# A change to a kernel

A Trainium2 kernel in raw Bass. Each change is traced through the code before it is run; then its result is given, and at the end why.

## The inputs

The reference program's inputs, by name, type and shape:

~~~text
x: float32 [4, 256, 256]
fside_BxS2xS2_0: float32 [4, 256, 256]
ctx_1024: float32 [4, 256, 128]
L0_attn_w_kv_a: float32 [256, 320]
L0_attn_q_a_gamma: float32 [192]
L0_attn_w_qb: float32 [192, 3072]
L0_attn_kv_a_gamma: float32 [64]
L0_attn_w_kvb: float32 [64, 4096]
L0_attn_w_o: float32 [2048, 256]
L0_ffn_router_w: float32 [32, 256]
L0_ffn_e_bias: float32 [32]
L0_ffn_W_gate: float32 [32, 256, 128]
L0_ffn_W_up: float32 [32, 256, 128]
L0_ffn_W_down: float32 [32, 128, 256]
L0_ffn_shared_gate: float32 [256, 256]
L0_ffn_shared_up: float32 [256, 256]
L0_ffn_shared_down: float32 [256, 256]
~~~

## The kernel

This version passes the check below. Parts that the changes do not touch are left out, as marked.

~~~python
from contextlib import ExitStack
import concourse.bass as bass
from concourse import mybir
ALU = mybir.AluOpType
ACT = mybir.ActivationFunctionType
AX = mybir.AxisListType
F32 = mybir.dt.float32
BF16 = mybir.dt.bfloat16
U32 = mybir.dt.uint32
P = 128
B, S, D = 4, 256, 256
NT = B * S // P
NJ = S // P
KD = D // P
NH, DN, DR, DV, QL, KL = 16, 128, 64, 128, 192, 64
DQK = KL + DR
HC = 4
GH = 4
NHU = B * NH
E, TOPK, NG, TKG = 32, 4, 8, 3
EG = E // NG
CAP = 40
SLOTS = E * CAP
NS = SLOTS // P
XG = 4
NG_E = E // XG
XR = 64
I = 128
WE = 2 * KD * I + D
SM_SCALE = 1.0 / float(DN + DR) ** 0.5
EPS_LN, EPS_RMS, EPS_Q, QMAX = 1e-5, 1e-6, 1e-6, 127.0
ROUND = 12582912.0
NOSLOT = 4096.0
BANK_S, BANK_PT, BANK_O, BANK_Q, BANK_W = 0, 2, 3, 4, 5
NBANK = 8
PT_DVE = 0
NW = NBANK - BANK_W
C_ID, C_MASK, C_TRI, C_COS, C_SIN, C_I32, C_I8, C_SLOT0 = 0, 128, 256, 384, 512, 640, 672, 680
NCONST = 712
SLOTS_A, SLOTS_B, SLOTS_C = 9, 10, 5
NHOME = SLOTS_A + SLOTS_B + SLOTS_C
CROSS_AND_ROUTE = (
    ("x_stats", 0), ("x_norm", 2), ("x_T", 4), ("x_smooth", 2), ("x_scale", 1), ("x_back", 4), ("x_qscale", 1),
    ("x_round", 2), ("x_qT", 4), ("x_mm", 3), ("x_tanh", 1), ("x_gate", 1), ("x_smooth2", 2), ("x_scale2", 1),
    ("x_back2", 4), ("x_qscale2", 1), ("x_round2", 2), ("x_qT2", 4), ("x_mm2", 3), ("r_stats", 0), ("r_norm", 2),
    ("r_T", 4), ("r_logit", 3), ("r_groups", 1), ("r_best", 1), ("r_choose", 1), ("r_weights", 1), ("r_pos", 4),
    ("r_slots", 1)) + tuple((f"scatter{i}", 4) for i in range(NJ * TOPK))
def plan():
    places = [[] for _ in range(4 * NHU + 200)]
    steps = [("setup",), ("ln1_stats", 0), ("ln1_norm", 0), ("hT", 0), ("hT", 1), ("fused", 0), ("fused", 1),
             ("prepT", 0), ("latents", 0), ("prepT", 1), ("latents", 1), ("latT", 0), ("prepM", 0),
             ("prepT", 2), ("latT", 1), ("prepT", 3), ("prepT", 4), ("prepM", 1), ("prepT", 5), ("prepT", 6),
             ("prepM", 2), ("prepT", 7), ("ln1_stats", 1), ("ln1_norm", 1), ("prepM", 3)]
    for p, at in ((4, 0), (5, 3), (6, 9), (7, 13)):
        places[at].append(("prepT", 2 * p))
        places[at + 1].append(("prepT", 2 * p + 1))
        places[at + 3].append(("prepM", p))
    for b, at in ((1, 6), (2, 36), (3, 50)):
        if b > 1:
            places[at - 4].append(("ln1_stats", b))
            places[at - 2].append(("ln1_norm", b))
        for t in (2 * b, 2 * b + 1):
            for kind, gap in (("hT", 0), ("fused", 2), ("latents", 5), ("latT", 8)):
                places[at + gap].append((kind, t))
            at += 5
    units = [(NJ * b + j, c) for b in range(B) for c in range(NH // HC) for j in range(NJ)]
    ahead = 3
    for u in units[:ahead]:
        steps += [("q",) + u, ("rope",) + u, ("qT",) + u]
    for b in range(B):
        at = 4 * (NH * (b + 1) + 3) + 2 if b < B - 1 else 4 * NHU
        places[at].append(("y", 2 * b))
        places[at + 2].append(("y_add", 2 * b))
        places[at + 4].append(("y", 2 * b + 1))
        places[at + 5].append(("y_add", 2 * b + 1))
        at += 2
        at += 4
        for kind, gap in CROSS_AND_ROUTE:
            at += gap if b < B - 1 else min(gap, 2)
            places[at].append(("scatter", b, int(kind[-1])) if kind[:-1] == "scatter" else (kind, b))
        places[4 * (NH * b + (15 if b else 2)) + 3].append(("wx", b))
    places[4 * 5 + 1].append(("rwT",))
    for i in range(3):
        places[4 * (6 + i) + 1].append(("shT", i))
    steps += [("attention",)]
    for hn in range(NHU):
        steps.append(("scores", hn))
        steps += places[4 * hn]
        if hn >= 2:
            steps.append(("probsT", hn - 2))
        steps += places[4 * hn + 1]
        u = hn // 2 + ahead
        if u < len(units) and hn % 2 == 0:
            steps.append(("q",) + units[u])
        steps += places[4 * hn + 2]
        if u < len(units) and hn % 2 == 0:
            steps.append(("rope",) + units[u])
        if hn >= 4 and hn % 2 == 0:
            steps.append(("pv", hn // 2 - 2))
        steps += places[4 * hn + 3]
        if u < len(units) and hn % 2 == 1:
            steps.append(("qT",) + units[u])
    steps += [("probsT", NHU - 2), ("pv", NHU // 2 - 2), ("probsT", NHU - 1), ("pv", NHU // 2 - 1), ("tail",)]
    fill = [(f"s{i}", bb) for bb in range(B - 1) for i in range(2)]
    at = 0
    for i, place in enumerate(places[4 * NHU:]):
        steps += place
        at += 1
        if i > 20 and i % 7 == 0 and fill:
            steps.append(fill.pop(0))
    assert not fill
    steps += [("s0", B - 1), ("s1", B - 1)]
    steps += [("xpT", i) for i in range(NS // 2)]
    for g in range(NG_E + 2):
        if g < NG_E:
            steps.append(("gate_up", g))
        if 0 < g <= NG_E:
            steps.append(("hidT", g - 1))
        if g > 1:
            steps.append(("down", g - 2))
    for t in range(NT):
        steps.append(("combine", t))
    return steps
ITEMS = {
    "hT": [("hT", 1)], "fused": [("fused", 1)], "latT": [("latT", 1)],
    "prepT": [("prepT", 1)], "prepM": [("prepM", 1)],
    "q": [("q", 1)], "qT": [("qT", 1)], "y": [("y", 1)],
    "wx": [("fsT", 1), ("cxT", 1)], "rwT": [("rwT", 1)], "shT": [("shT", 1)],
    "x_T": [("xT", 1)], "x_back": [("xs", 1), ("ws", 1)], "x_qT": [("xqT", 1), ("xb", 1)],
    "x_mm": [("h1", 1)], "x_back2": [("as", 1)], "x_qT2": [("aqT", 1), ("wb", 1)], "x_mm2": [("h2", 1)],
    "r_T": [("h3T", 1)], "r_logit": [("logit", 1)], "r_pos": [("pos", 1)],
    "s0": [("sg", 1), ("su", 1)], "s1": [("sd", 1)],
    "xpT": [("xpT", 1)], "gate_up": [("gu", 1)], "hidT": [("hidT", 1)], "down": [("dn", 1)],
}
class Ring:
    def __init__(self, steps):
        self.at = {}
        filled, emptied, n = [0] * NBANK, [0] * NBANK, 0
        ring = list(range(NBANK))
        self.before_attention = None
        for step in steps:
            if step[0] == "attention":
                self.before_attention = list(emptied)
                ring = list(range(BANK_W, NBANK))
            elif step[0] == "tail":
                ring = list(range(NBANK))
            for name, empties in ITEMS.get(step[0], []):
                if name in ("q", "qT"):
                    k = BANK_Q
                else:
                    k = ring[n % len(ring)]
                    n += 1
                self.at[(name,) + step[1:]] = (k, emptied[k], filled[k] + 1, emptied[k] + empties)
                filled[k] += 1
                emptied[k] += empties
def decoder_layer(nc, x, fside, ctx_w, w_kv_a, q_gamma, w_qb, kv_gamma, w_kvb, w_o, router_w, e_bias,
                  w_gate, w_up, w_down, sh_gate, sh_up, sh_down, consts, out):
    steps = plan()
    ring = Ring(steps)
    xp_dram = nc.dram_tensor("expert_rows", (SLOTS, D), F32, kind="Internal").ap()
    y_dram = nc.dram_tensor("expert_out", (E * XR, D), F32, kind="Internal").ap()
    with ExitStack() as stack:
        def sb(name, shape, dt=F32):
            return stack.enter_context(nc.sbuf_tensor(name, shape, dt))
        def sem(name):
            return stack.enter_context(nc.semaphore(name))
        psum = stack.enter_context(nc.psum_tensor("psum", [P, NBANK, 512], F32))
# ... lines 168 to 179 left out
        bias_e = sb("e_bias", [P, E])
        w_mo = sb("w_folded_out", [P, NH // 2, D])
        fs = sb("fside", [P, B, 2, D])
        cx = sb("ctx", [P, B, 2, I])
        rwT = sb("router_wT", [P, KD, E])
        shT = sb("shared_wT", [P, 3, KD, D])
        reg_a = sb("region_a", [P, 6912])
        reg_b = sb("region_b", [P, 8192])
# ... lines 188 to 193 left out
        qT = reg_b[:, 4096:6144].rearrange("p (c h t) -> p c h t", c=2, h=HC)
        wf0 = reg_c[:, 0:2048].rearrange("p (h m) -> p h m", h=NH)
        wf1 = reg_c[0:64, 2048:4096].rearrange("p (h m) -> p h m", h=NH)
        oT = reg_g[:, :].rearrange("p (b i t) -> p b i t", b=2, i=NH // 2)
        xpT = reg_g[:, 0:KD * (SLOTS + XR - CAP)].rearrange("p (k s) -> p k s", k=KD)
# ... lines 199 to 204 left out
        def home(e):
            s = e % NHOME
            if s < SLOTS_A:
                r, o = reg_a, s * WE
            elif s < SLOTS_A + SLOTS_B:
                r, o = reg_b, (s - SLOTS_A) * WE
            else:
                r, o = reg_c, (s - SLOTS_A - SLOTS_B) * WE
            return r[:, o:o + WE]
        def gate_up_of(e):
            return home(e)[:, 0:2 * KD * I].rearrange("p (k m) -> p k m", k=KD)
        def down_of(e):
            return home(e)[:, 2 * KD * I:WE]
# ... lines 218 to 221 left out
        probsT = reg_t[:, 1152:2688].rearrange("p (u q) -> p u q", u=4)
# ... lines 223 to 261 left out
        h3T = sb("h_moeT", [P, B, KD, S])
# ... lines 263 to 291 left out
        sg = {n: sem(n) for n in names}
# ... lines 293 to 296 left out
        def c_(o, n):
            return cst[:, o:o + n]
        ident = c_(C_ID, P)
        def bank(item):
            return psum[:, ring.at[item][0], :]
        def wait_empty(eng, item):
            k, before, _, _ = ring.at[item]
            if before:
                eng.wait_ge(bank_emptied[k], before)
        def wait_filled(eng, item):
            k, _, filled, _ = ring.at[item]
            eng.wait_ge(bank_filled[k], filled)
        def wait_emptied(eng, item):
            k, _, _, after = ring.at[item]
            eng.wait_ge(bank_emptied[k], after)
        def fills(ins, item):
            ins.then_inc(bank_filled[ring.at[item][0]], 1)
        def empties(ins, item):
            ins.then_inc(bank_emptied[ring.at[item][0]], 1)
        step_no = {}
        for step in steps:
# ... lines 318 to 320 left out
        def nth(*step):
            return step_no[step][1]
        q_order = [step for step in steps if step[0] == "qT"]
        @block.sync
        def _(sp):
            def load_expert(e):
                s = ld_experts[e // XG]
                w = gate_up_of(e)
                sp.dma_start(w[:, :, 0:I], w_gate[e].rearrange("(k p) i -> p k i", p=P)).then_inc(s, 16)
                sp.dma_start(w[:, :, I:], w_up[e].rearrange("(k p) i -> p k i", p=P)).then_inc(s, 16)
                sp.dma_start(down_of(e), w_down[e]).then_inc(s, 16)
# ... lines 332 to 369 left out
            for e in range(SLOTS_A + SLOTS_B, NHOME):
                load_expert(e)
            sp.wait_ge(sg["scores_ready"], NHU)
            for e in range(SLOTS_A + 5, SLOTS_A + 8):
                load_expert(e)
            for b in range(B):
                sp.wait_ge(scattered[b], 16 * NJ * TOPK)
            for i in range(NS // 2):
                sp.dma_start(rows[:, 2 * i:2 * i + 2, :],
# ... lines 379 to 381 left out
            def store_outputs(i):
                wait_emptied(sp, ("dn", i))
                sp.dma_start(yv[:, 2 * i:2 * i + 2, :], ybuf[:, i % 3, :].rearrange("p (i d) -> p i d", i=2)
                             ).then_inc(y_stored[i], 16)
            for e in range(NHOME, E):
                if (e - NHOME) % XG == 0:
                    wait_filled(sp, ("dn", (e - NHOME) // XG))
                load_expert(e)
                if (e - NHOME) % XG == XG - 1:
# ... lines 391 to 399 left out
        def _(pe):
            def mm(out_, lhsT, rhs, first=True, last=True):
                return nc.tensor.matmul(out_, lhsT, rhs, start=first, stop=last)
            def mm_halves(out_, lhsT, rhs, first=True, last=True):
                h = P // 2
                mm(out_[0:h], lhsT[:, 0:h], rhs, first, last)
                return mm(out_[h:P], lhsT[:, h:P], rhs, first, last)
            def turn(out_, in_, idn=None):
                return nc.tensor.transpose(out_, in_, ident if idn is None else idn)
            def bf(item):
                return bank(item).bitcast(BF16)
            for step in steps:
# ... lines 412 to 438 left out
                elif kind == "prepT":
                    h, = a
                    if h % (NH // 2) == 0:
                        pe.wait_ge(ld_fold[h // (NH // 2)], 16 * 4)
                    wait_empty(pe, step)
                    turn(bank(step)[:, 0:P], wq0[:, h, :])
# ... lines 445 to 459 left out
                elif kind == "q":
# ... lines 461 to 469 left out
                    fills(mm(bank(step), qn1[:, t, :], wf1[:, HC * c:HC * (c + 1), :], False, True), step)
                elif kind == "qT":
                    u = nth(*step)
                    pe.wait_ge(sg["rope_added"], u + 1)
# ... lines 474 to 481 left out
                elif kind == "scores":
                    hn, = a
                    b, n = hn // NH, hn % NH
                    if n == 0:
                        for j in range(NJ):
                            wait_emptied(pe, ("latT", NJ * b + j))
                    if n % HC == 0:
                        for j in range(NJ):
                            wait_emptied(pe, ("qT", NJ * b + j, n // HC))
                    if hn >= 2:
                        pe.wait_ge(sg["exp_done"], hn - 1)
                    o = psum[:, BANK_S + hn % 2, :]
                    q = qT[:, (hn // HC) % 2, n % HC, :]
                    mm(o[:, 0:P], id_bf[:], mask_bf[:], True, False)
                    mm(o[0:64, 0:64], q[:, 0:64], kT[:, b, 0:64], False, True)
                    mm(o[64:P, 0:P], q[:, 64:P], kT[:, b, 0:P], False, True)
                    mm(o[:, P:3 * P], q[:, P:2 * P], kT[:, b, :], True, False)
                    mm(o[:, 2 * P:3 * P], id_bf[:], mask_bf[:], False, True).then_inc(sg["scores_ready"], 1)
                elif kind == "probsT":
                    hn, = a
                    pe.wait_ge(sg["probs_normed"], hn + 1)
# ... lines 503 to 506 left out
                    last.then_inc(sg["probsT_done"], 1)
                elif kind == "pv":
                    pr, = a
                    b = pr // (NH // 2)
                    pe.wait_ge(sg["probsT_copied"], 2 * pr + 2)
                    if pr % 2 == 0 and pr:
                        pe.wait_ge(sg["heads_copied"], pr // 2)
                    c0 = (pr % 2) * S
                    for i in range(2):
                        mm(ps_o[i * KL:(i + 1) * KL, c0:c0 + S], kv[:, 2 * b, 0:KL],
                           probsT[:, (2 * pr + i) % 4, 0:2 * P], True, False)
                    for i in range(2):
                        last = mm(ps_o[i * KL:(i + 1) * KL, c0 + P:c0 + S], kv[:, 2 * b + 1, 0:KL],
                                  probsT[:, (2 * pr + i) % 4, 2 * P:3 * P], False, True)
                    last.then_inc(sg["heads_done"], 1)
                elif kind == "tail":
                    pe.wait_ge(sg["exp_done"], NHU)
                    pe.wait_ge(sg["probsT_copied"], NHU)
                    pe.wait_ge(sg["heads_copied"], NHU // GH)
                elif kind == "y":
                    t, = a
                    pe.wait_ge(sg["heads_copied"], (NH // GH) * (t // NJ + 1))
                    wait_empty(pe, step)
                    for i in range(NH // 2):
                        last = mm(bank(step)[:, 0:D], oT[:, (t // NJ) % 2, i, (t % 2) * P:(t % 2 + 1) * P], w_mo[:, i, :], i == 0, i == NH // 2 - 1)
                    fills(last, step)
                elif kind == "wx":
                    b, = a
                    item = ("fsT", b)
                    if b == 0:
                        pe.wait_ge(ld["fs"], 16)
                        pe.wait_ge(ld["cx"], 16)
                    wait_empty(pe, item)
                    for k in range(KD):
                        for o in range(2):
                            last = turn(bank(item)[:, k * 256 + o * P:k * 256 + (o + 1) * P],
                                        fs[:, b, o, k * P:(k + 1) * P])
                    fills(last, item)
                    item = ("cxT", b)
                    wait_empty(pe, item)
                    for o in range(2):
                        last = turn(bank(item)[:, o * P:(o + 1) * P], cx[:, b, o, :])
                    fills(last, item)
                elif kind == "rwT":
# ... lines 551 to 554 left out
                    fills(last, step)
                elif kind == "shT":
                    i, = a
                    if i == 0:
# ... lines 559 to 564 left out
                    fills(last, step)
                elif kind == "x_T":
                    b, = a
                    item = ("xT", b)
# ... lines 569 to 574 left out
                    fills(last, item)
                elif kind == "x_back":
                    b, = a
                    for item, src in ((("xs", b), xsT), (("ws", b), wsT)):
                        if item[0] == "xs":
                            wait_emptied(pe, ("xT", b))
                        else:
                            pe.wait_ge(sg["scaledT_w"], b + 1)
                        wait_empty(pe, item)
# ... lines 584 to 626 left out
                elif kind == "x_qT2":
# ... lines 628 to 640 left out
                    fills(last, item)
                elif kind == "x_mm2":
                    b, = a
                    item = ("h2", b)
# ... lines 645 to 647 left out
                    for j in range(NJ):
                        last = mm(bank(item)[:, j * 256:(j + 1) * 256], f[:, j * P:(j + 1) * P], f[:, 256:512])
                    fills(last, item)
                elif kind == "r_T":
                    b, = a
                    item = ("h3T", b)
                    pe.wait_ge(sg["h_ready"], nth("r_stats", b) + 1)
                    wait_empty(pe, item)
# ... lines 656 to 659 left out
                    fills(last, item)
                elif kind == "r_logit":
                    b, = a
                    item = ("logit", b)
                    wait_emptied(pe, ("rwT",))
                    wait_emptied(pe, ("h3T", b))
                    wait_empty(pe, item)
                    for j in range(NJ):
                        for k in range(KD):
                            last = mm_halves(bank(item)[:, j * E:(j + 1) * E], h3T[:, b, k, j * P:(j + 1) * P],
                                      rwT[:, k, :], k == 0, k == KD - 1)
                    fills(last, item)
                elif kind == "r_pos":
                    b, = a
                    item = ("pos", b)
                    pe.wait_ge(sg["chosen_ready"], b + 1)
                    wait_empty(pe, item)
                    for j in range(NJ):
                        t = NJ * b + j
                        last = mm(bank(item)[:, j * E:(j + 1) * E], tri_bf[:], chosen[:, t, :], True, t == 0)
                        for tt in range(t):
                            last = mm(bank(item)[:, j * E:(j + 1) * E], ones_bf[:], chosen[:, tt, :],
                                      False, tt == t - 1)
                    fills(last, item)
                elif kind == "s0":
                    b, = a
                    for i, name in enumerate(("sg", "su")):
                        item = (name, b)
                        wait_emptied(pe, ("shT", i))
                        wait_emptied(pe, ("h3T", b))
                        wait_empty(pe, item)
                        for oh_ in range(2):
                            for k in range(KD):
                                last = mm(bank(item)[:, oh_ * 256:(oh_ + 1) * 256],
                                          shT[:, i, k, oh_ * P:(oh_ + 1) * P], h3T[:, b, k, :], k == 0, k == KD - 1)
                        fills(last, item)
                elif kind == "s1":
                    b, = a
                    item = ("sd", b)
                    wait_emptied(pe, ("shT", 2))
                    wait_emptied(pe, ("su", b))
                    wait_empty(pe, item)
                    for j in range(NJ):
                        for k in range(2):
                            last = mm(bank(item)[:, j * 256:(j + 1) * 256], act_s[:, b % 2, k, j * P:(j + 1) * P],
                                      shT[:, 2, k, :], k == 0, k == 1)
                    fills(last, item)
                elif kind == "xpT":
                    i, = a
                    pe.wait_ge(ld_rows[i], 16)
                    wait_empty(pe, step)
                    for k in range(KD):
                        for s in range(2):
                            last = turn(bank(step)[:, k * 256 + s * P:k * 256 + (s + 1) * P],
                                        rows[:, 2 * i + s, k * P:(k + 1) * P])
                    fills(last, step)
                elif kind == "gate_up":
                    g, = a
                    item = ("gu", g)
                    pe.wait_ge(ld_experts[g], 16 * 3 * XG)
                    for i in range((g * XG * CAP) // 256, min(-(-((g + 1) * XG * CAP + XR - CAP) // 256), NS // 2)):
                        wait_emptied(pe, ("xpT", i))
                    if g == 0:
                        pe.wait_ge(sg["padding_ready"], 1)
                    wait_empty(pe, item)
                    for pair in range(XG // 2):
                        for k in range(KD):
                            for side in range(2):
                                e = g * XG + 2 * pair + side
                                last = mm(bank(item)[side * XR:(side + 1) * XR, pair * 256:(pair + 1) * 256],
                                          xpT[:, k, e * CAP:e * CAP + XR], gate_up_of(e)[:, k, :],
                                          k == 0, k == KD - 1)
                    fills(last, item)
                elif kind == "hidT":
                    g, = a
                    wait_emptied(pe, ("gu", g))
                    wait_empty(pe, step)
                    for pair in range(XG // 2):
                        last = turn(bank(step)[:, pair * P:(pair + 1) * P], hE[:, g % 2, pair * P:(pair + 1) * P])
                    fills(last, step)
                elif kind == "down":
# ... lines 741 to 743 left out
                    wait_empty(pe, item)
                    for pair in range(XG // 2):
                        for side in range(2):
                            e = g * XG + 2 * pair + side
                            c0 = pair * P + side * XR
                            last = mm(bank(item)[side * XR:(side + 1) * XR, pair * 256:(pair + 1) * 256],
                                      hET[:, g % 2, c0:c0 + XR], down_of(e))
                    fills(last, item)
        @block.scalar
        def _(act):
            def copy(out_, in_, scale=1.0):
                return nc.scalar.activation(out_, in_, ACT.Copy, scale=scale)
            for step in steps:
# ... lines 757 to 796 left out
                elif kind == "qT":
# ... lines 798 to 800 left out
                    C = (NH // HC) * b + c
# ... lines 802 to 815 left out
                elif kind == "probsT" and a[0] % 2 != PT_DVE:
                    hn, = a
                    act.wait_ge(sg["probsT_done"], hn + 1)
                    if hn >= 4:
                        act.wait_ge(sg["heads_done"], hn // 2 - 1)
                    copy(probsT[:, hn % 4, :], ps_pt[:, 0:384]).then_inc(sg["probsT_copied"], 1)
                elif kind == "pv" and a[0] % 2 == 1:
                    pr, = a
# ... lines 824 to 828 left out
                    if b == 1 and i0 == 0:
                        act.wait_ge(sg["xp_zeroed"], 16 * (NS // 2))
                    copy(oT[:, b % 2, i0:i0 + 2, :].rearrange("p i t -> p (i t)"), ps_o
                         ).then_inc(sg["heads_copied"], 1)
                elif kind == "wx":
                    b, = a
# ... lines 835 to 857 left out
                elif kind == "x_qscale":
                    b, = a
                    act.wait_ge(sg["inv_ready"], b + 1)
                    if b >= 1:
                        act.wait_ge(sg["q2_ready"], b)
                    for i, item in enumerate((("xs", b), ("ws", b))):
                        for j in range(2):
                            last = copy(qa[:, 2 * i + j, :], bank(item)[:, j * 256:(j + 1) * 256],
                                        sm[:, b, 14 + 2 * i + j:15 + 2 * i + j])
                        empties(last, item)
                elif kind == "x_qT":
                    b, = a
                    wait_filled(act, ("xqT", b))
# ... lines 871 to 877 left out
                elif kind == "x_tanh":
                    b, = a
                    wait_emptied(act, ("h1", b))
                    nc.scalar.activation(gu[:, 2, :], gu[:, 0, :], ACT.Tanh, scale=0.5).then_inc(sg["gate_tanh"], 1)
                elif kind == "x_scale2":
                    b, = a
                    act.wait_ge(sg["smooth_ready2"], b + 1)
# ... lines 885 to 896 left out
                    b, = a
                    wait_filled(act, ("aqT", b))
                    wait_filled(act, ("h1", b))
                    empties(copy(qTs[:].rearrange("p a d -> p (a d)")[:, 0:512],
                                 bank(("aqT", b)).bitcast(BF16)[:, 0:512]), ("aqT", b))
                    wait_filled(act, ("wb", b))
                    empties(copy(sbc[:, 1, :], bank(("wb", b))[:, 0:256]), ("wb", b))
                elif kind == "r_T":
                    b, = a
                    wait_filled(act, ("h3T", b))
                    empties(copy(h3T[:, b].rearrange("p k t -> p (k t)"), bank(("h3T", b))), ("h3T", b))
                elif kind == "r_logit":
                    b, = a
                    wait_filled(act, ("logit", b))
                    if b >= 1:
                        act.wait_ge(sg["weights_ready"], b)
                    empties(nc.scalar.activation(sc[:, 0, :], bank(("logit", b))[:, 0:NJ * E], ACT.Exp, scale=-1.0),
                            ("logit", b))
                elif kind == "s0":
                    b, = a
                    wait_filled(act, ("sg", b))
                    if b >= 1:
                        wait_emptied(act, ("su", b - 1))
                    nc.scalar.activation(es[:, 0, :], bank(("sg", b)), ACT.Tanh, scale=0.5
                                         ).then_inc(sg["shared_tanh"], 1)
                elif kind == "xpT" and a[0] % 2 == 0:
                    i, = a
                    wait_filled(act, step)
                    empties(copy(xpT[:, :, i * 256:(i + 1) * 256],
                                 bank(step).rearrange("p (k s) -> p k s", k=KD)), step)
                elif kind == "gate_up":
                    g, = a
                    wait_filled(act, ("gu", g))
                    if g >= 2:
                        wait_emptied(act, ("gu", g - 2))
                    nc.scalar.activation(
                        th[:, g % 2, :].rearrange("p (i m) -> p i m", i=2),
                        bank(("gu", g)).rearrange("p (i two m) -> p i two m", i=2, two=2)[:, :, 0, :],
                        ACT.Tanh, scale=0.5).then_inc(sg["expert_tanh"], 1)
                elif kind == "hidT":
                    g, = a
# ... lines 938 to 948 left out
        def _(dve):
            v = nc.vector
            chain = [0]
            def link(ins):
                chain[0] += 1
                ins.then_inc(sg["dve_chain"], 1)
                dve.wait_ge(sg["dve_chain"], chain[0])
            def normalise(hn):
                dve.wait_ge(sg["exp_done"], hn + 1)
                link(v.reciprocal(rsum[:, hn, :], sums[:, hn, :]))
                pr = probs[:, hn % 3, :]
                v.tensor_scalar(pr[:, 0:P], pr[:, 0:P], rsum[:, hn, 0:1], None, ALU.mult)
                v.tensor_scalar(pr[:, P:3 * P], pr[:, P:3 * P], rsum[:, hn, 1:2], None, ALU.mult
                                ).then_inc(sg["probs_normed"], 1)
            def ln_stats(tag, b):
                for j in range(NJ):
                    link(v.bn_stats(stats[:, j, :], xres[:, NJ * b + j, :]))
                for j in range(NJ):
                    last = v.bn_aggr(mv[:, tag, NJ * b + j, :], stats[:, j, :])
                last.then_inc(sg["ln_stats"], 1)
            def ln_normalise(tag, b, i, dst):
                dve.wait_ge(sg["ln_rstd"], i + 1)
                for j in range(NJ):
                    t = NJ * b + j
                    last = v.tensor_scalar(dst(j), xres[:, t, :], mv[:, tag, t, 0:1], rstd[:, tag, t:t + 1],
                                           ALU.subtract, ALU.mult)
                last.then_inc(sg["h_ready"], 1)
            for step in steps:
# ... lines 977 to 1055 left out
                elif kind == "probsT":
# ... lines 1057 to 1059 left out
                    if hn % 2 == PT_DVE:
                        dve.wait_ge(sg["probsT_done"], hn + 1)
                        if hn >= 4:
                            dve.wait_ge(sg["heads_done"], hn // 2 - 1)
                        v.tensor_copy(probsT[:, hn % 4, :], ps_pt[:, 0:384]).then_inc(sg["probsT_copied"], 1)
                elif kind == "y_add":
                    t, = a
# ... lines 1067 to 1069 left out
                    if t == NT - 1:
                        v.memset(xpT[:, :, SLOTS:], 0.0).then_inc(sg["padding_ready"], 1)
                elif kind == "wx":
                    b, = a
# ... lines 1074 to 1184 left out
                elif kind == "r_norm":
                    b, = a
                    if b >= 2:
                        dve.wait_ge(scattered[b - 2], 16 * NJ * TOPK)
                        wait_filled(dve, ("h3T", b - 2))
                    ln_normalise(2, b, nth("r_stats", b), lambda j: h3[:, b % 2, j, :])
                elif kind == "r_groups":
# ... lines 1192 to 1235 left out
                elif kind == "r_choose":
# ... lines 1237 to 1243 left out
                    link(last)
                    link(v.tensor_copy(tif[:], topi[:, :, 0:TOPK]))
                    oh4 = oh.rearrange("p (j k e) -> p j k e", j=NJ, k=TOPK)
                    ohp4 = ohp.rearrange("p (j k e) -> p j k e", j=NJ, k=TOPK)
                    link(v.tensor_tensor(
                        oh4, c_(C_I32, E).rearrange("p (a o g) -> p a o g", a=1, o=1).broadcast_to([P, NJ, TOPK, E]),
                        tif[:].rearrange("p j (k o) -> p j k o", o=1).broadcast_to([P, NJ, TOPK, E]), ALU.is_equal))
                    with nc.allow_low_precision("zeros and ones"):
                        v.tensor_reduce(chosen[:, NJ * b:NJ * (b + 1), :], oh4.rearrange("p j k e -> p j e k"), AX.X,
                                        ALU.add).then_inc(sg["chosen_ready"], 1)
                elif kind == "r_weights":
                    b, = a
                    oh4 = oh.rearrange("p (j k e) -> p j k e", j=NJ, k=TOPK)
                    ohp4 = ohp.rearrange("p (j k e) -> p j k e", j=NJ, k=TOPK)
                    link(v.tensor_tensor(
                        ohp4, oh4, sc[:, 1, :].rearrange("p (j o e) -> p j o e", j=NJ, o=1
                                                         ).broadcast_to([P, NJ, TOPK, E]), ALU.mult))
                    wk = slotf[:, 0, :].rearrange("p (j k) -> p j k", j=NJ)
                    link(v.tensor_reduce(wk, ohp4, AX.X, ALU.add))
# ... lines 1263 to 1266 left out
                    link(v.tensor_scalar(ws_, ws_, 2.5, None, ALU.mult))
                    v.tensor_tensor(wk, wk, ws_.rearrange("p (j o) -> p j o", o=1).broadcast_to([P, NJ, TOPK]),
                                    ALU.mult).then_inc(sg["weights_ready"], 1)
                elif kind == "r_slots":
                    b, = a
                    item = ("pos", b)
                    wait_filled(dve, item)
                    pos = bank(item)[:, 0:NJ * E]
                    oh4 = oh.rearrange("p (j k e) -> p j k e", j=NJ, k=TOPK)
                    ohp4 = ohp.rearrange("p (j k e) -> p j k e", j=NJ, k=TOPK)
                    v.tensor_scalar(rt[:, 0, :], pos, float(CAP), NOSLOT, ALU.is_ge, ALU.mult)
                    empties(v.tensor_tensor(
                        rt[:, 1, :].rearrange("p (j e) -> p j e", j=NJ), pos.rearrange("p (j e) -> p j e", j=NJ),
                        c_(C_SLOT0, E).rearrange("p (o e) -> p o e", o=1).broadcast_to([P, NJ, E]), ALU.add), item)
                    wait_emptied(dve, item)
                    link(v.tensor_tensor(rt[:, 2, :], rt[:, 0, :], rt[:, 1, :], ALU.add))
                    link(v.tensor_tensor(
                        ohp4, oh4, rt[:, 2, :].rearrange("p (j o e) -> p j o e", j=NJ, o=1
                                                         ).broadcast_to([P, NJ, TOPK, E]), ALU.mult))
                    sl = slotf[:, 1, :]
                    link(v.tensor_reduce(sl.rearrange("p (j k) -> p j k", j=NJ), ohp4, AX.X, ALU.add))
                    tt = slice(NJ * b, NJ * (b + 1))
                    v.tensor_copy(scat[:, tt, :].rearrange("p j k -> p (j k)"), sl)
                    link(v.tensor_scalar(slotf[:, 3, :], sl, float(SLOTS - 1), None, ALU.min))
                    v.scalar_tensor_tensor(gath[:, tt, :].rearrange("p j k -> p (j k)"),
                                           tif[:].rearrange("p j k -> p (j k)"), float(XR - CAP), slotf[:, 3, :],
                                           ALU.mult, ALU.add)
                    link(v.tensor_scalar(slotf[:, 2, :], sl, float(SLOTS), None, ALU.is_lt))
                    dve.wait_ge(sg["weights_ready"], b + 1)
                    v.tensor_tensor(wtok[:, tt, :].rearrange("p j k -> p (j k)"), slotf[:, 0, :], slotf[:, 2, :],
                                    ALU.mult).then_inc(sg["slots_ready"], 1)
                elif kind == "s0":
                    b, = a
                    dve.wait_ge(sg["shared_tanh"], b + 1)
                    empties(v.scalar_tensor_tensor(es[:, 1, :], es[:, 0, :], 1.0, bank(("sg", b)),
                                                   ALU.add, ALU.mult), ("sg", b))
                    wait_emptied(dve, ("sg", b))
                    wait_filled(dve, ("su", b))
                    if b >= 2:
                        wait_filled(dve, ("sd", b - 2))
                    empties(v.scalar_tensor_tensor(act_s[:, b % 2].rearrange("p k t -> p (k t)"), es[:, 1, :], 0.5,
                                                   bank(("su", b)), ALU.mult, ALU.mult), ("su", b))
                elif kind == "s1":
                    b, = a
                    item = ("sd", b)
                    wait_filled(dve, item)
                    xb = xres[:, NJ * b:NJ * (b + 1), :].rearrange("p j d -> p (j d)")
                    empties(v.tensor_tensor(xb, bank(item), xb, ALU.add), item)
                elif kind == "xpT" and a[0] % 2 == 1:
                    i, = a
                    wait_filled(dve, step)
                    empties(v.tensor_copy(xpT[:, :, i * 256:(i + 1) * 256],
                                          bank(step).rearrange("p (k s) -> p k s", k=KD)), step)
                elif kind == "gate_up":
                    g, = a
                    item = ("gu", g)
                    dve.wait_ge(sg["expert_tanh"], g + 1)
                    gu4 = bank(item).rearrange("p (i two m) -> p i two m", i=2, two=2)
                    tg = th[:, g % 2, :].rearrange("p (i m) -> p i m", i=2)
                    gg = th[:, 2 + g % 2, :].rearrange("p (i m) -> p i m", i=2)
                    link(v.scalar_tensor_tensor(gg, tg, 1.0, gu4[:, :, 0, :], ALU.add, ALU.mult))
# ... lines 1328 to 1331 left out
                elif kind == "combine":
                    t, = a
                    if t == 0:
                        for b in range(B):
                            wait_emptied(dve, ("sd", b))
                    for k in range(TOPK):
                        n = (t % 2) * TOPK + k
                        dve.wait_ge(gathered[n], 16 * (t // 2 + 1))
                        ins = v.scalar_tensor_tensor(xres[:, t, :], gbuf[:, n, :], wtok[:, t, k:k + 1],
                                                     xres[:, t, :], ALU.mult, ALU.add)
                        if k < TOPK - 1:
                            link(ins)
                    ins.then_inc(sg["combined"], 1)
        @block.gpsimd
        def _(pool):
            g = nc.gpsimd
            chain = [0]
            def link(ins):
                chain[0] += 1
                ins.then_inc(sg["pool_chain"], 1)
                pool.wait_ge(sg["pool_chain"], chain[0])
            for step in steps:
# ... lines 1354 to 1388 left out
                elif kind == "scatter":
                    b, i = a
                    if i == 0:
                        pool.wait_ge(sg["slots_ready"], b + 1)
                        if b == 0:
                            pool.wait_ge(sg["xp_zeroed"], 16 * (NS // 2))
                    j, k = i // TOPK, i % TOPK
                    g.indirect_dma_start(
# ... lines 1397 to 1399 left out
                elif kind == "combine":
# ... lines 1401 to 1406 left out
                    for k in range(TOPK):
                        n = (t % 2) * TOPK + k
                        g.indirect_dma_start(
                            out=gbuf[:, n, :], out_offset=None, in_=y_dram,
                            in_offset=bass.IndirectOffsetOnAxis(ap=gath[:, t, k:k + 1], axis=0),
                            bounds_check=E * XR - 1, oob_is_err=False).then_inc(gathered[n], 16)
def shape_constants():
    import numpy as np
# ... lines 1415 to 1430 left out
_INS = ['x', 'fside_BxS2xS2_0', 'ctx_1024', 'L0_attn_w_kv_a', 'L0_attn_q_a_gamma', 'L0_attn_w_qb',
        'L0_attn_kv_a_gamma', 'L0_attn_w_kvb', 'L0_attn_w_o', 'L0_ffn_router_w', 'L0_ffn_e_bias', 'L0_ffn_W_gate',
        'L0_ffn_W_up', 'L0_ffn_W_down', 'L0_ffn_shared_gate', 'L0_ffn_shared_up', 'L0_ffn_shared_down']
def kernel(**inputs):
# ... lines 1435 to 1442 left out
    for name, a in given.items():
        arrays[f"in_{name}_dram"] = a
        args.append(nc.dram_tensor(f"in_{name}_dram", a.shape, _mybir.dt.from_np(a.dtype), kind="ExternalInput").ap())
    args.append(nc.dram_tensor("out_0_dram", (B, S, D), F32, kind="ExternalOutput").ap())
# ... lines 1447 to 1450 left out
~~~

## The check

Each version is built for the chip and then run in the instruction-level simulator with its race detector on. The run must end, and the outputs must be finite and agree with the reference within bounds. A version can fail by a data race, a semaphore race, a deadlock, NaN or inf, wrong values, a read of memory that it has not written, or a refusal by the build. The simulator fills memory that was never written with NaN and refuses most reads of bytes that still belong to an earlier tile. The race detector takes semaphore waits and drains, with what follows from them, as order. Queue order serves between TensorE's matmuls and transposes, except in the row-tile case below; on another engine it does not order a compute instruction's write after an earlier compute instruction's read, whatever the distance. It also counts as data races, when nothing orders them, two engines on one PSUM bank and 32-partition quadrant, reads included; two matmuls from different row tiles of one tiling mode into one bank and quadrant; and two Pool instructions in which different Q7 cores both read or both write the same 16 partitions, the cores being counted from each operand's start partition. A wait on an engine's compute instruction covers its earlier compute instructions. Most reads of SBUF or PSUM bytes last written under another tensor's name are refused, padding included.

## Change 1, to the kernel above

~~~diff
--- before.py
+++ after.py
@@ -67,18 +67,25 @@
     ahead = 3
     for u in units[:ahead]:
         steps += [("q",) + u, ("rope",) + u, ("qT",) + u]
+    def late(kind, b):
+        return ("scatter", b, int(kind[7:])) if kind.startswith("scatter") else (kind, b)
     for b in range(B):
-        at = 4 * (NH * (b + 1) + 3) + 2 if b < B - 1 else 4 * NHU
-        places[at].append(("y", 2 * b))
+        places[4 * (NH * b + (13 if b else 2)) + 3].append(("wx", b))
+        if b == B - 1:
+            break
+        at = 4 * (NH * (b + 1) + 3) + 2
+        places[at].append(("y_first", 2 * b))
+        places[at].append(("y_last", 2 * b))
         places[at + 2].append(("y_add", 2 * b))
-        places[at + 4].append(("y", 2 * b + 1))
+        places[at + 4].append(("y_first", 2 * b + 1))
+        places[at + 4].append(("y_last", 2 * b + 1))
         places[at + 5].append(("y_add", 2 * b + 1))
-        at += 2
-        at += 4
+        at += 6
         for kind, gap in CROSS_AND_ROUTE:
-            at += gap if b < B - 1 else min(gap, 2)
-            places[at].append(("scatter", b, int(kind[-1])) if kind[:-1] == "scatter" else (kind, b))
-        places[4 * (NH * b + (15 if b else 2)) + 3].append(("wx", b))
+            at += gap if b < B - 2 else min(gap, 3)
+            if b == B - 2 and kind.startswith("scatter"):
+                break
+            places[at].append(late(kind, b))
     places[4 * 5 + 1].append(("rwT",))
     for i in range(3):
         places[4 * (6 + i) + 1].append(("shT", i))
@@ -100,18 +107,33 @@
         steps += places[4 * hn + 3]
         if u < len(units) and hn % 2 == 1:
             steps.append(("qT",) + units[u])
-    steps += [("probsT", NHU - 2), ("pv", NHU // 2 - 2), ("probsT", NHU - 1), ("pv", NHU // 2 - 1), ("tail",)]
-    fill = [(f"s{i}", bb) for bb in range(B - 1) for i in range(2)]
-    at = 0
-    for i, place in enumerate(places[4 * NHU:]):
-        steps += place
-        at += 1
-        if i > 20 and i % 7 == 0 and fill:
-            steps.append(fill.pop(0))
-    assert not fill
-    steps += [("s0", B - 1), ("s1", B - 1)]
-    steps += [("xpT", i) for i in range(NS // 2)]
+    b = B - 1
+    rest = [step for place in places[4 * NHU:] for step in place]
+    steps += [("probsT", NHU - 2), ("pv", NHU // 2 - 2)] + rest[:1]
+    steps += [("y_first", 2 * b), ("probsT", NHU - 1)] + rest[1:3]
+    steps += [("y_first", 2 * b + 1), ("pv", NHU // 2 - 1), ("tail",)] + rest[3:5]
+    steps += [("y_last", 2 * b), ("y_last", 2 * b + 1)] + rest[5:]
+    steps += [("y_add", 2 * b), ("y_add", 2 * b + 1)]
+    fill = {
+        "x_T": [("s_gate", 0), ("s_up", 0)], "x_smooth": [("s_silu", 0)], "x_scale": [("s_mul", 0)],
+        "x_back": [("s_down", 0), ("s_gate", 1)], "x_round": [("s_silu", 1)],
+        "x_mm": [("s_up", 1), ("s_gate", 2)], "x_smooth2": [("s_add", 0)], "x_scale2": [("s_mul", 1)],
+        "x_back2": [("s_down", 1)], "x_round2": [("s_silu", 2), ("s_add", 1)],
+        "x_mm2": [("s_up", 2)], "r_norm": [("s_mul", 2)], "r_logit": [("s_down", 2), ("s_gate", 3)],
+        "r_pos": [("s_up", 3)],
+        "r_slots": [("s_add", 2), ("s_silu", 3), ("s_mul", 3), ("s_down", 3), ("s_add", 3)]}
+    scatters = [("scatter", b - 1, i) for i in range(NJ * TOPK)]
+    for kind, _ in CROSS_AND_ROUTE:
+        steps.append(late(kind, b))
+        if kind in ("x_norm", "x_smooth", "x_scale", "x_qscale", "x_round", "x_qT", "x_smooth2", "x_scale2"):
+            steps.append(scatters.pop(0))
+        steps += fill.get(kind, [])
+    assert not scatters
+    turned = 0
     for g in range(NG_E + 2):
+        while turned < min(-(-((g + 1) * XG * CAP + XR - CAP) // (2 * P)), NS // 2):
+            steps.append(("xpT", turned))
+            turned += 1
         if g < NG_E:
             steps.append(("gate_up", g))
         if 0 < g <= NG_E:
@@ -124,12 +146,12 @@
 ITEMS = {
     "hT": [("hT", 1)], "fused": [("fused", 1)], "latT": [("latT", 1)],
     "prepT": [("prepT", 1)], "prepM": [("prepM", 1)],
-    "q": [("q", 1)], "qT": [("qT", 1)], "y": [("y", 1)],
+    "q": [("q", 1)], "qT": [("qT", 1)], "y_first": [("y", 1)],
     "wx": [("fsT", 1), ("cxT", 1)], "rwT": [("rwT", 1)], "shT": [("shT", 1)],
     "x_T": [("xT", 1)], "x_back": [("xs", 1), ("ws", 1)], "x_qT": [("xqT", 1), ("xb", 1)],
     "x_mm": [("h1", 1)], "x_back2": [("as", 1)], "x_qT2": [("aqT", 1), ("wb", 1)], "x_mm2": [("h2", 1)],
     "r_T": [("h3T", 1)], "r_logit": [("logit", 1)], "r_pos": [("pos", 1)],
-    "s0": [("sg", 1), ("su", 1)], "s1": [("sd", 1)],
+    "s_gate": [("sg", 1)], "s_up": [("su", 1)], "s_down": [("sd", 1)],
     "xpT": [("xpT", 1)], "gate_up": [("gu", 1)], "hidT": [("hidT", 1)], "down": [("dn", 1)],
 }
 class Ring:
@@ -523,13 +545,19 @@
                     pe.wait_ge(sg["exp_done"], NHU)
                     pe.wait_ge(sg["probsT_copied"], NHU)
                     pe.wait_ge(sg["heads_copied"], NHU // GH)
-                elif kind == "y":
+                elif kind in ("y_first", "y_last"):
                     t, = a
-                    pe.wait_ge(sg["heads_copied"], (NH // GH) * (t // NJ + 1))
-                    wait_empty(pe, step)
-                    for i in range(NH // 2):
-                        last = mm(bank(step)[:, 0:D], oT[:, (t // NJ) % 2, i, (t % 2) * P:(t % 2 + 1) * P], w_mo[:, i, :], i == 0, i == NH // 2 - 1)
-                    fills(last, step)
+                    item = ("y", t)
+                    n = NH // 2 - 2
+                    quads = (NH // GH) * (t // NJ) + (NH // GH - 1 if kind == "y_first" else NH // GH)
+                    pe.wait_ge(sg["heads_copied"], quads)
+                    if kind == "y_first":
+                        wait_empty(pe, item)
+                    for i in range(n) if kind == "y_first" else range(n, NH // 2):
+                        last = mm(bank(item)[:, 0:D], oT[:, (t // NJ) % 2, i, (t % 2) * P:(t % 2 + 1) * P],
+                                  w_mo[:, i, :], i == 0, i == NH // 2 - 1)
+                    if kind == "y_last":
+                        fills(last, item)
                 elif kind == "wx":
                     b, = a
                     item = ("fsT", b)
@@ -681,19 +709,19 @@
                             last = mm(bank(item)[:, j * E:(j + 1) * E], ones_bf[:], chosen[:, tt, :],
                                       False, tt == t - 1)
                     fills(last, item)
-                elif kind == "s0":
-                    b, = a
-                    for i, name in enumerate(("sg", "su")):
-                        item = (name, b)
-                        wait_emptied(pe, ("shT", i))
-                        wait_emptied(pe, ("h3T", b))
-                        wait_empty(pe, item)
-                        for oh_ in range(2):
-                            for k in range(KD):
-                                last = mm(bank(item)[:, oh_ * 256:(oh_ + 1) * 256],
-                                          shT[:, i, k, oh_ * P:(oh_ + 1) * P], h3T[:, b, k, :], k == 0, k == KD - 1)
-                        fills(last, item)
-                elif kind == "s1":
+                elif kind in ("s_gate", "s_up"):
+                    b, = a
+                    i = ("s_gate", "s_up").index(kind)
+                    item = (("sg", "su")[i], b)
+                    wait_emptied(pe, ("shT", i))
+                    wait_emptied(pe, ("h3T", b))
+                    wait_empty(pe, item)
+                    for oh_ in range(2):
+                        for k in range(KD):
+                            last = mm(bank(item)[:, oh_ * 256:(oh_ + 1) * 256],
+                                      shT[:, i, k, oh_ * P:(oh_ + 1) * P], h3T[:, b, k, :], k == 0, k == KD - 1)
+                    fills(last, item)
+                elif kind == "s_down":
                     b, = a
                     item = ("sd", b)
                     wait_emptied(pe, ("shT", 2))
@@ -912,7 +940,7 @@
                         act.wait_ge(sg["weights_ready"], b)
                     empties(nc.scalar.activation(sc[:, 0, :], bank(("logit", b))[:, 0:NJ * E], ACT.Exp, scale=-1.0),
                             ("logit", b))
-                elif kind == "s0":
+                elif kind == "s_gate":
                     b, = a
                     wait_filled(act, ("sg", b))
                     if b >= 1:
@@ -1295,18 +1323,20 @@
                     dve.wait_ge(sg["weights_ready"], b + 1)
                     v.tensor_tensor(wtok[:, tt, :].rearrange("p j k -> p (j k)"), slotf[:, 0, :], slotf[:, 2, :],
                                     ALU.mult).then_inc(sg["slots_ready"], 1)
-                elif kind == "s0":
+                elif kind == "s_silu":
                     b, = a
                     dve.wait_ge(sg["shared_tanh"], b + 1)
                     empties(v.scalar_tensor_tensor(es[:, 1, :], es[:, 0, :], 1.0, bank(("sg", b)),
                                                    ALU.add, ALU.mult), ("sg", b))
+                elif kind == "s_mul":
+                    b, = a
                     wait_emptied(dve, ("sg", b))
                     wait_filled(dve, ("su", b))
                     if b >= 2:
                         wait_filled(dve, ("sd", b - 2))
                     empties(v.scalar_tensor_tensor(act_s[:, b % 2].rearrange("p k t -> p (k t)"), es[:, 1, :], 0.5,
                                                    bank(("su", b)), ALU.mult, ALU.mult), ("su", b))
-                elif kind == "s1":
+                elif kind == "s_add":
                     b, = a
                     item = ("sd", b)
                     wait_filled(dve, item)
~~~

### Trace

1. The hunks in order.
 - plan(), block loop: `wx` moves to 13 instead of 15. For b = 3 the loop breaks before y and cross. For b = 2 gaps become `min(gap, 3)` and the list stops at the scatters. y splits into `y_first`/`y_last`.
 - plan(), tail: batch 3's y, cross and route become a hand-written list with shared-expert steps in `fill`. The scatters of b = 2 are spread over it, and `xpT` is issued just before the `gate_up` that needs it.
 - ITEMS: `y_first` owns ("y", t); `s_gate`, `s_up` and `s_down` own sg, su and sd.
 - PE: y is accumulated in two parts, 6 and 2 matmuls; s0 is split.
 - ACT: the tanh of s0 is renamed `s_gate`.
 - DVE: s0 becomes `s_silu` + `s_mul`; s1 becomes `s_add`.

2. `rest` for b = 2. `at` starts at 4*51+2 = 206 and is 212 at x_stats. With the capped gaps: x_T 217, x_back 223, x_qT 229, x_mm 232, x_back2 240, x_mm2 249, r_norm 251, r_T 254, r_logit 257, r_groups 258, r_best 259, r_choose 260, r_weights 261, r_pos 264, r_slots 265. Places from 256 on hold seven steps, so `rest[:1]` is r_logit, `rest[1:3]` is groups and best, `rest[3:5]` is choose and weights, and `rest[5:]` is pos and slots. `wx` of batch 3 sits at 247, before the tail.

3. Does y_first hold a bank that pos needs before y_add? Ring items before y 6: hT, fused, latT 8 each, prepT 16, prepM 8 make 48; wx 8, rwT 1, shT 3 make 60; six earlier y make 66; cross gives 13 per batch for three batches less pos, 38, so 104. y 6 has n = 104, 104 % 3 = 2, bank 7. y 7 has n = 105, bank 5. After tail, pos has n = 106, 106 % 8 = 2, bank 2. The banks differ, so pos does not wait for `y_add`, which DVE reaches after r_slots.

4. Is the partial y sum safe? `y_first` of t = 6 waits heads_copied for 4*3+3 = 15, that is three quads of this batch, i 0 to 5. Copies come at odd pairs, and the 15th is at pair 29, before `("pv", 30)`. `y_last` waits 16, given after pair 31. Start is set only at i == 0 and stop at i == 7. No other ring item uses bank 7 or 5 between, so the bits set by the first part are kept, as the Trainium skill's PSUM page describes for `has_written`. No defect shows in this hunk.

5. Banks for batch 3's cross: xT 107 -> 3, sg0 -> 4, su0 -> 5, xs -> 6, ws -> 7, sd0 -> 0, sg1 -> 1, xqT -> 2, xb -> 3, h1 -> 4, su1 -> 5, sg2 -> 6, as -> 7, sd1 -> 0, aqT -> 1, wb -> 2, h2 -> 3. su0 takes y 7's bank, emptied by y_add, which stands earlier. sd1 takes bank 0, for which s_add(0) is placed at x_smooth2, before x_back2. The ring itself puts no later step in front of an earlier one here.

6. Reuse of `es`. ACT's tanh of b writes es[:, 0, :] after `wait_emptied(act, ("su", b - 1))`, met by s_mul(b - 1), which follows s_silu(b - 1), the reader. s_silu(b) writes es[:, 1, :] after `shared_tanh` >= b + 1, hence after s_mul(b - 1) has read it. There is no race. The same wait, however, now binds the placement of s_gate(b) on ACT relative to s_mul(b - 1) on DVE.

7. Is each s_gate(b) placed after s_mul(b - 1)?
 - b = 1: s_gate at x_back, s_mul(0) at x_scale, earlier. Satisfied.
 - b = 3: s_gate at r_logit, s_mul(2) at r_norm, earlier. Satisfied.
 - b = 2: s_gate is in `"x_mm": [("s_up", 1), ("s_gate", 2)]`, while s_mul(1) is in `"x_scale2": [("s_mul", 1)]`, later. The order is x_mm, s_up(1), s_gate(2), x_tanh, x_gate, x_smooth2, s_add(0), x_scale2, s_mul(1).

8. Does that inversion close a cycle? ACT at s_gate(2) waits sg(2) filled, then `wait_emptied(act, ("su", 1))`, bank 5 at the count after su(1). Only `empties(..., ("su", b))` in DVE's s_mul(1) brings the count there: bank 5's next item waits for that same emptying. So ACT stands still before its next step, x_tanh of b = 3, whose activation gives `sg["gate_tanh"]`.
 DVE must pass x_gate and x_smooth2 of batch 3 before s_mul(1). The bodies of those steps are left out. The printed x_tanh writes gu[:, 2, :] from gu[:, 0, :] and signals `gate_tanh`, which the step named x_gate is there to consume, and x_smooth2 and x_scale2 work on the gated result (ACT's x_scale2 itself waits `smooth_ready2`). If DVE waits for `gate_tanh`, directly or through another engine's x_gate, it cannot reach s_mul(1). The cycle is then: ACT s_gate(2) -> DVE s_mul(1) -> DVE x_gate -> ACT x_tanh, which is queued behind s_gate(2).

9. Did the earlier form avoid this? Before, s0(b) held sg, su and both DVE multiplies in one step, so DVE's emptying of su(b - 1) stood in the list before ACT's next tanh. The split drops that guarantee, and no hunk alters the wait in `s_gate`. PE offers no way out: s_up(1) is already issued at x_mm and fills su(1), but only DVE empties it.

10. Remaining places. Scatters of b = 2 go one per step at eight kinds, of which NJ * TOPK = 8 are needed, so `assert not scatters` holds; the pops run i = 0 first, and that one waits `slots_ready`. xpT: for g = 0 the bound is ceil(184/256) = 1, for g = 1 ceil(344/256) = 2, the same formula as the wait in gate_up. s_add(b) waits sd filled, with s_down earlier. s_mul(2) waits sd(0) filled, issued at x_back. These are consistent.

11. Weighing. The one fault is the wait of s_gate(2) on ACT for a DVE step placed after steps that need ACT's x_tanh. It does not depend on timing, since both queues run in order. The only unseen piece is that x_gate or x_smooth2 holds DVE until the tanh, which the data flow calls for. The forecast is a hang in the last batch's cross part.

Verdict before the run: it deadlocks (chance of passing: 8 in 100).

### Result

The version deadlocked.

~~~text
DeadlockException: Deadlock detected!
simulate(): machine quiescent with 16 timeline(s) still parked — deadlock:
  Core 0: DVE waits for ACT, ACT waits for DVE.
  Core 0: DVE is stuck at I-5012 (TensorScalarPtr, kernel.py:1169): gate_tanh (S
~~~

## Trying a fix

Steps 7 and 8 found it: DVE stuck at I-5012, kernel.py:1169, on `gate_tanh` is the wait step 8 inferred, ACT's being `s_gate(2)`; the message is cut at "(S". Placing `s_mul(1)` before `s_gate(2)` leaves the ring order alone. The other pairs are in order.

~~~diff
--- before.py
+++ after.py
@@ -118,5 +118,5 @@
         "x_T": [("s_gate", 0), ("s_up", 0)], "x_smooth": [("s_silu", 0)], "x_scale": [("s_mul", 0)],
         "x_back": [("s_down", 0), ("s_gate", 1)], "x_round": [("s_silu", 1)],
-        "x_mm": [("s_up", 1), ("s_gate", 2)], "x_smooth2": [("s_add", 0)], "x_scale2": [("s_mul", 1)],
+        "x_mm": [("s_up", 1), ("s_mul", 1), ("s_gate", 2)], "x_smooth2": [("s_add", 0)],
         "x_back2": [("s_down", 1)], "x_round2": [("s_silu", 2), ("s_add", 1)],
         "x_mm2": [("s_up", 2)], "r_norm": [("s_mul", 2)], "r_logit": [("s_down", 2), ("s_gate", 3)],
~~~

DVE now empties su(1) before it waits for `gate_tanh`, so ACT can pass `s_gate(2)` and reach `x_tanh`. `s_mul(1)` needs only sg(1) emptied and su(1) filled, both from earlier steps, and it owns no ring item, so no bank moves. The remaining risk is a fault the hang hid: a left-out buffer reused around the earlier `wx`, or a race among the steps after the tail. That weighs less than the plain ordering argument. Chance of passing: 80 in 100.

The patched version passed the check.

The pass confirms that with `s_mul(1)` ahead of `s_gate(2)` the run ends, with no race and with outputs in bounds; the patched version was not run on a chip. The patch cures the fault. It gives up the later place of `s_mul(1)`, so DVE now waits for `s_up(1)` before `x_gate`. Moving `s_gate(2)` behind `s_mul(1)` at `x_scale2` is another place, not run.

## Why change 1 failed

The deciding rule is this: an engine takes its queue in order, so neither a step that ends another engine's wait nor any step ahead of it in its own queue may need, directly or through other engines, something queued behind that wait. Before the change each `s0(b)` held both DVE multiplies, so `s_mul(b - 1)` always stood earlier. The Trainium skill's PSUM page gives ScalarE and VectorE strict FIFO queues, so a chip would hang too (not run).

The trace in hindsight. Steps 7 and 8 decided it, and they hold. Recounted: y 6 at n = 104, bank 7; `pos` at n = 106, bank 2; su(1) at n = 117, bank 5; eight scatters for eight places. Step 8 rested on the left-out bodies of `x_gate` and `x_smooth2` for DVE's wait on `gate_tanh`; the message settled that doubt. The printed part of the message does not name ACT's own wait; it is read from the code, and the pass with only `s_mul(1)` moved bears it out. The run of the patched version showed no second fault.

To carry over. When one step is split into parts that are placed separately in a shared order, check for each wait inherited from the old step, at every batch index, that neither the step meeting it nor any step ahead of that one in its engine's queue needs, directly or through other engines, something queued behind the waiter.
